# A change to a kernel

A Trainium2 kernel in Tile for eight cores. Each change is traced through the code before it is run; then its result is given, and at the end why.

## The inputs

From the reference program:

~~~python
kernel_name = 'mk_xattn_ffn_d2_seqx_r4_dc2b4e'
~~~

The reference program's inputs, by name, type and shape, before any split over the cores:

~~~text
x: bfloat16 [8, 256, 256]
ctx_1024: bfloat16 [8, 256, 256]
L0_xattn_Wq: bfloat16 [256, 256]
L0_xattn_bq: bfloat16 [256]
L0_xattn_Wk: bfloat16 [256, 256]
L0_xattn_bk: bfloat16 [256]
L0_xattn_Wv: bfloat16 [256, 256]
L0_xattn_bv: bfloat16 [256]
L0_xattn_Wo: bfloat16 [256, 256]
L0_xattn_bo: bfloat16 [256]
L0_ffn_router_weight: bfloat16 [8, 256]
L0_ffn_w1: bfloat16 [8, 512, 256]
L0_ffn_w2: bfloat16 [8, 256, 256]
L1_xattn_Wq: bfloat16 [256, 256]
L1_xattn_bq: bfloat16 [256]
L1_xattn_Wk: bfloat16 [256, 256]
L1_xattn_bk: bfloat16 [256]
L1_xattn_Wv: bfloat16 [256, 256]
L1_xattn_bv: bfloat16 [256]
L1_ffn_router_w: bfloat16 [8, 256]
L1_ffn_actor_w1: bfloat16 [50, 256]
L1_ffn_actor_b1: bfloat16 [50]
L1_ffn_actor_w2: bfloat16 [6, 50]
L1_ffn_actor_b2: bfloat16 [6]
L1_ffn_gate_w: bfloat16 [8, 672, 256]
L1_ffn_up_w: bfloat16 [8, 672, 256]
L1_ffn_down_w: bfloat16 [8, 256, 672]
~~~

## The kernel

This version passes the check below.

~~~python
import concourse.bass as bass
from concourse import mybir
from concourse.masks import make_identity
BF = mybir.dt.bfloat16
H16 = mybir.dt.float16
F = mybir.dt.float32
A = mybir.ActivationFunctionType
AX = mybir.AxisListType
OP = mybir.AluOpType
EPS = 1e-5
RG = [list(range(8))]
def input_shard_spec():
    b = ("core_a", "core_b", "hbm")
    return {"x": (b, None, None), "ctx_1024": (b, None, None)}
def kernel(tc, ins, outs):
    nc = tc.nc
    from contextlib import ExitStack
    with ExitStack() as es:
        cst = es.enter_context(tc.sbuf_pool(name="cst", bufs=1))
        class Stream:
            pass
        S = []
        for t in range(2):
            st = Stream()
            st.t = t
            st.wk = es.enter_context(tc.sbuf_pool(name=f"wk{t}", bufs=1))
            st.wk4 = es.enter_context(tc.sbuf_pool(name=f"wq{t}", bufs=4))
            st.wk8 = es.enter_context(tc.sbuf_pool(name=f"wr{t}", bufs=7))
            st.lg = es.enter_context(tc.psum_pool(name=f"plg{t}", bufs=1))
            S.append(st)
        U = [es.enter_context(tc.psum_pool(name=f"pun{i}", bufs=1)) for i in range(4)]
        tr = es.enter_context(tc.psum_pool(name="ptr", bufs=1))
        pfl = es.enter_context(tc.psum_pool(name="pfl", bufs=1))
        es.enter_context(tc.manual_schedule())
        busy = [None, None]
        used = [0, 0, 0, 0, 0]
        def bank(pool, name, dt=F, own2=False):
            if isinstance(pool, int):
                own = [0, 1] if pool == 0 else [2, 3]
                if busy[1 - pool] is None and not own2:
                    own = [0, 1, 2, 3]
                i = min(own, key=lambda j: used[j])
                used[4] += 1
                used[i] = used[4]
                pool = U[i]
            return pool.tile([128, 512 if dt == F else 1024], dt, tag="b", name=name)
        def full(name):
            ap = ins[name]
            return ap[tuple(slice(None) for _ in ap.shape)]
        def fl2(ap):
            return ap.rearrange("p a b -> p (a b)")
        W = {}
        P0, P1 = "L0_xattn_", "L1_xattn_"
        def mkw(key, eng):
            W[key] = cst.tile([128, 3, 256], BF, name=key)
            eng.memset(W[key][:, 2, :], 0.0)
        def loadw(key, bias, eng, eng2):
            t = W[key]
            eng.dma_start(out=t[:, 0:2, :], in_=full(key).rearrange("(k p) n -> p k n", p=128))
            eng2.dma_start(out=t[0:1, 2, :], in_=full(bias).unsqueeze(0))
        ident1 = cst.tile([128, 1], H16, name="ident1")
        nc.gpsimd.memset(ident1[:], 1.0)
        zer = cst.tile([128, 128], H16, name="zer")
        nc.vector.memset(zer[:], 1.0)
        flb = [None]
        def fill(n, cols=128):
            if flb[0] == "off":
                return
            if flb[0] is None:
                flb[0] = bank(pfl, "flb")
            for _ in range(n):
                nc.tensor.matmul(flb[0][:, 0:cols], zer[:], zer[:, 0:cols], start=True, stop=True, skip_group_check=True)
        ident = cst.tile([128, 128], H16, name="ident")
        make_identity(nc, ident[:])
        xb = cst.tile([128, 2, 256], BF, name="xb")
        ctxT = cst.tile([128, 2, 256], BF, name="ctxT")
        nc.sync.dma_start_transpose(out=ctxT[:], in_=full("ctx_1024").rearrange("o s h -> (o s) h"))
        nc.scalar.dma_start(out=xb[:], in_=full("x").rearrange("o (t p) h -> p (o t) h", p=128))
        VA = {}
        for l in range(2):
            S[l].qb = cst.tile([128, 4, 4, 128], H16, name=f"qb{l}")
            nc.vector.memset(S[l].qb[:].rearrange("p a b c -> p (a b c)"), 0.0)
            VA[l] = cst.tile([128, 2, 16, 17], H16, name=f"VA{l}")
            nc.gpsimd.memset(VA[l][:, :, :, 16:17], 1.0)
        for k in ("Wk", "Wq", "Wv", "Wo"):
            mkw(P0 + k, nc.gpsimd)
        loadw(P0 + "Wk", P0 + "bk", nc.scalar, nc.gpsimd)
        loadw(P0 + "Wq", P0 + "bq", nc.scalar, nc.gpsimd)
        loadw(P0 + "Wv", P0 + "bv", nc.sync, nc.gpsimd)
        loadw(P0 + "Wo", P0 + "bo", nc.sync, nc.gpsimd)
        ones = cst.tile([128, 256], BF, name="ones")
        mhalf = cst.tile([128, 1], F, name="mhalf")
        nc.vector.memset(mhalf[:], -0.5)
        QW, KW, KT = {}, {}, {}
        for l in range(2):
            KW[l] = cst.tile([128, 3, 16, 32], BF, name=f"WkP{l}")
            QW[l] = cst.tile([128, 3, 16, 32], BF, name=f"WqP{l}")
        nc.vector.memset(KW[0][:], 0.0)
        nc.vector.memset(QW[0][:], 0.0)
        nc.vector.memset(ones[:], 1.0)
        w1T, w2T, gT, uT, dT = [], [], [], [], []
        w1f = full("L0_ffn_w1").rearrange("e i h -> (e i) h")
        w2f = full("L0_ffn_w2").rearrange("e h i -> (e h) i")
        gf = full("L1_ffn_gate_w").rearrange("e i h -> (e i) h")
        uf = full("L1_ffn_up_w").rearrange("e i h -> (e i) h")
        df = full("L1_ffn_down_w").rearrange("e h i -> (e h) i")
        def ldT(lst, name, shape, src):
            t = cst.tile(shape, BF, name=f"{name}{len(lst)}")
            nc.sync.dma_start_transpose(out=t[:], in_=src)
            lst.append(t)
        for c in range(4):
            ldT(w1T, "w1T", [128, 2, 1024], w1f[c * 1024:(c + 1) * 1024, :])
            if c % 2 == 0:
                ldT(w2T, "w2T", [128, 2, 1024], w2f[c * 512:c * 512 + 1024, :])
        for c in range(4):
            ldT(gT, "gT", [128, 2, 1344], gf[c * 1344:(c + 1) * 1344, :])
            ldT(uT, "uT", [128, 2, 1344], uf[c * 1344:(c + 1) * 1344, :])
            ldT(dT, "dT", [128, 5, 512], df[c * 512:(c + 1) * 512, 0:640])
        def prep_pads(l, eng, nm):
            dst = (KW if nm == "k" else QW)[l]
            eng.tensor_copy(dst[:, :, :, 0:16], W[f"L{l}_xattn_W{nm}"][:].rearrange("p k (h d) -> p k h d", d=16))
            eng.memset(dst[0:1, 2, :, 16:17], 4.0 if nm == "k" else (-3.0, -4.0)[l])
        def kv_k(l, pool, gp, dve=False):
            if gp == 0:
                KT[l] = cst.tile([128, 4, 256], H16, name=f"KT{l}")
            pt = bank(pool, "kps")
            for gi in range(2):
                g = gp * 2 + gi
                for k in range(3):
                    nc.tensor.matmul(pt[:, gi * 256:(gi + 1) * 256], fl2(KW[l][:, k, 4 * g:4 * g + 4, :]), ctxT[:, k, :] if k < 2 else ones[:], start=(k == 0), stop=(k == 2))
                    if gi * 3 + k < 5:
                        yield
            o = fl2(KT[l][:, 2 * gp:2 * gp + 2, :])
            if dve:
                nc.vector.tensor_scalar(out=o, in0=pt[:], scalar1=0.25, scalar2=None, op0=OP.mult)
            else:
                nc.scalar.activation(o, pt[:], A.Copy, scale=0.25)
            yield
        def kv_v(l, pool):
            va = VA[l]
            pt = bank(pool, "vps")
            for kb in range(2):
                for k in range(3):
                    nc.tensor.matmul(pt[:, kb * 256:(kb + 1) * 256], ctxT[:, k, kb * 128:(kb + 1) * 128] if k < 2 else ones[:, 0:128], W[f"L{l}_xattn_Wv"][:, k, :], start=(k == 0), stop=(k == 2))
                    if kb * 3 + k < 5:
                        yield
            nc.vector.tensor_copy(va[:, :, :, 0:16], pt[:].rearrange("p (k h d) -> p k h d", k=2, d=16))
            yield
        def kv1():
            flb[0] = "off"
            for gp in range(2):
                yield from kv_k(1, pfl, gp, True)
                for _ in range(3):
                    yield
            yield from kv_v(1, pfl)
            flb[0] = None
            yield
            prep_router()
            yield
        tab = ["exp"]
        tiny = cst.tile([128, 1], F, name="tiny")
        def table(name):
            if tab[0] != name:
                nc.scalar.activation(tiny[:], mhalf[:], A.Exp if name == "exp" else A.Silu)
                tab[0] = name
        def evac(o, i, dve):
            if dve:
                nc.vector.tensor_copy(o, i)
            else:
                nc.scalar.activation(o, i, A.Copy)
        rcs = cst.tile([128, 2, 2, 16], F, name="rcs")
        flag = cst.tile([1, 1], mybir.dt.int32, name="flag")
        def safe():
            ok = cst.tile([128, 2, 2, 16], F, name="ok")
            okl = cst.tile([128, 2, 2, 16], F, name="okl")
            for l, lo, hi in ((0, 0.005, 6e4), (1, 0.005, 6e4)):
                nc.vector.tensor_scalar(out=okl[:, l], in0=rcs[:, l], scalar1=1 / hi, scalar2=None, op0=OP.is_gt)
                nc.vector.scalar_tensor_tensor(out=ok[:, l], in0=rcs[:, l], scalar=1 / lo, in1=okl[:, l], op0=OP.is_lt, op1=OP.mult)
            yield
            om = cst.tile([128, 1], F, name="om")
            nc.vector.tensor_reduce(out=om[:], in_=ok[:].rearrange("p a b c -> p (a b c)"), axis=AX.X, op=OP.min)
            omh = cst.tile([128, 1], H16, name="omh")
            nc.vector.tensor_copy(omh[:], om[:])
            yield
            flb[0] = "off"
            fp = bank(pfl, "flagps")
            nc.tensor.matmul(fp[0:1, 0:1], omh[:], ident1[:], start=True, stop=True)
            yield
            nc.vector.tensor_scalar(out=flag[:], in0=fp[0:1, 0:1], scalar1=-1.0, scalar2=128.0, op0=OP.mult, op1=OP.add)
            yield
        def g_max(l, s):
            nm = s.wk.tile([128, 16, 32], H16, name="nm")
            nc.vector.memset(nm[:], 0.0)
            q1 = s.wk.tile([128, 512], F, name="q1")
            nc.vector.tensor_copy(q1[:], s.qps[:])
            for h in range(16):
                sb = bank(s.t, "smax")
                nc.tensor.matmul(sb[:, 0:256], s.qb[:, h % 4, h // 4, :], KT[l][:, h // 4, :], start=True, stop=True)
                nc.vector.tensor_reduce(out=nm[:, h, 16:17], in_=sb[:, 0:256], axis=AX.X, op=OP.max, negate=True)
                yield 0.6
            pt = bank(tr, "nmT", H16)
            for g in range(4):
                nc.tensor.transpose(pt[:, g * 128:(g + 1) * 128], fl2(nm[:, 4 * g:4 * g + 4, :]), ident[:])
            nc.vector.tensor_tensor(out=q1[:], in0=q1[:], in1=pt[:, 0:512], op=OP.add)
            spread(s, q1, True)
            yield 0.6
        trb = [False]
        def take():
            while trb[0]:
                yield 0.15
            trb[0] = True
        def g_ln(s, src, tag, dve=False, tb=None):
            wk = s.wk
            st = wk.tile([128, 6], F, name="st")
            mv = wk.tile([128, 2], F, name="mv")
            nc.vector.bn_stats(st[:], src)
            yield 0.45
            nc.vector.bn_aggr(mv[:], st[:])
            rstd = wk.tile([128, 1], F, name="rstd")
            nc.vector.tensor_scalar(out=mv[:, 1:2], in0=mv[:, 1:2], scalar1=EPS, scalar2=None, op0=OP.add)
            nc.gpsimd.tensor_tensor(out=rstd[:], in0=mv[:, 1:2], in1=mhalf[:], op=OP.pow)
            yield 1.15
            xn = wk.tile([128, 256], H16, name="xn")
            nc.vector.tensor_scalar(out=xn[:], in0=src, scalar1=mv[:, 0:1], scalar2=rstd[:], op0=OP.subtract, op1=OP.mult)
            yield 0.45
            if tb is None:
                yield from take()
            pt = bank(tb or tr, "xTps", H16)
            for k in range(2):
                nc.tensor.transpose(pt[:, k * 128:(k + 1) * 128], xn[:, k * 128:(k + 1) * 128], ident[:])
            yield 0.3
            s.hT = wk.tile([128, 2, 128], H16, name="hT" + tag)
            evac(fl2(s.hT[:]), pt[:, 0:256], dve)
            if tb is None:
                trb[0] = False
            yield 0.4
        def spread(s, ps, dve):
            for j in range(4):
                r = slice(32 * j, 32 * j + 32)
                evac(s.qb[r, j, :, :].rearrange("p g t -> p (g t)"), ps[r, 0:512], j % 2 == 0 if dve is None else dve)
        def g_q(l, s, dve=None):
            yield from take()
            qps = bank(tr, "qps")
            for g in range(4):
                for k in range(3):
                    nc.tensor.matmul(qps[:, g * 128:(g + 1) * 128], fl2(QW[l][:, k, 4 * g:4 * g + 4, :]), s.hT[:, k, :] if k < 2 else ones[:, 0:128], start=(k == 0), stop=(k == 2))
            s.qps = qps
            yield 0.9
            spread(s, qps, dve)
            trb[0] = False
            yield 1.3
        def g_attn(l, s, ahead, side=None, npc=3):
            ops = s.ops = bank(s.lg, "ops")
            sbs = {}
            def scores(b):
                g, kb = b // 2, b % 2
                sb = sbs[b] = bank(s.t, "st", own2=(l == 1))
                nc.tensor.matmul(sb[:].rearrange("p (j t) -> p j t", j=4), KT[l][:, g, kb * 128:(kb + 1) * 128], s.qb[:, :, g, :], start=True, stop=True)
            for b in range(ahead):
                scores(b)
            yield 0.4
            Es = {}
            def av(b):
                g, kb = b // 2, b % 2
                for j in range(4):
                    h = 4 * g + j
                    nc.tensor.matmul(ops[:, h * 17:h * 17 + 17], Es[b][:, j, :], VA[l][:, kb, h, :], start=(b == 0 and j == 0), stop=(kb == 1), skip_group_check=True)
            for b in range(8):
                Es[b] = s.wk4.tile([128, 4, 128], H16, name="E")
                nc.scalar.activation(fl2(Es[b][:]), sbs[b][:], A.Exp)
                if b:
                    av(b - 1)
                if b + ahead < 8:
                    scores(b + ahead)
                elif busy[1 - s.t] is None:
                    fill(4)
                if side is not None:
                    for _ in range(npc):
                        if next(side, "end") == "end":
                            fill(1)
                elif busy[1 - s.t] is None:
                    fill(2)
                yield 0.5
            for _ in side or ():
                pass
            if busy[1 - s.t] is None:
                fill(6)
            av(7)
            yield 0.3
        def g_norm(l, s, src, dve=False):
            wk = s.wk
            ov = s.ops[:, 0:272].rearrange("p (h d) -> p h d", d=17)
            rc = rcs[:, l, s.t, :]
            nc.vector.reciprocal(rc, ov[:, :, 16])
            yield 0.3
            rcb = rc.unsqueeze(2).to_broadcast([128, 16, 16])
            xo = wk.tile([128, 256], F, name=f"xo{l}")
            cx = wk.tile([128, 256], H16 if l == 0 else F, name=f"cx{l}")
            nc.vector.tensor_tensor(out=cx[:].rearrange("p (h d) -> p h d", d=16), in0=ov[:, :, 0:16], in1=rcb, op=OP.mult)
            if l == 0:
                yield 0.5
                yield from take()
                pt = bank(tr, "cTps", H16)
                for k in range(2):
                    nc.tensor.transpose(pt[:, k * 128:(k + 1) * 128], cx[:, k * 128:(k + 1) * 128], ident[:])
                yield 0.3
                cT = wk.tile([128, 2, 128], H16, name="cT")
                evac(fl2(cT[:]), pt[:, 0:256], dve)
                trb[0] = False
                yield 0.4
                yield from take()
                po = bank(tr, "wops")
                for k in range(3):
                    nc.tensor.matmul(po[:, 0:256], cT[:, k, :] if k < 2 else ones[:, 0:128], W["L0_xattn_Wo"][:, k, :], start=(k == 0), stop=(k == 2))
                yield 0.5
                nc.vector.tensor_tensor(out=xo[:], in0=po[:, 0:256], in1=src, op=OP.add)
                trb[0] = False
                yield 0.5
            else:
                nc.vector.tensor_tensor(out=xo[:], in0=cx[:], in1=src, op=OP.add)
                yield 0.8
            s.x = xo[:]
        rT, aT, dL = [], {}, []
        tri = cst.tile([128, 8, 8], F, name="tri")
        rwn = cst.tile([8, 2, 256], BF, name="rwn")
        aw1n = cst.tile([50, 256], BF, name="aw1n")
        aw2n = cst.tile([6, 50], BF, name="aw2n")
        dn = cst.tile([128, 2, 8, 32], BF, name="dn")
        identb = cst.tile([128, 128], BF, name="identb")
        b1z = cst.tile([128, 56], BF, name="b1z")
        def loads2():
            g = nc.gpsimd
            g.dma_start(out=rwn[:, 0, :], in_=full("L0_ffn_router_weight"))
            g.dma_start(out=rwn[:, 1, :], in_=full("L1_ffn_router_w"))
            g.dma_start(out=aw1n[:], in_=full("L1_ffn_actor_w1"))
            g.dma_start(out=aw2n[:], in_=full("L1_ffn_actor_w2"))
            for k in "kvq":
                mkw(P1 + "W" + k, g)
                loadw(P1 + "W" + k, P1 + "b" + k, g, g)
            g.memset(tri[:], 0.0)
            for e in range(1, 8):
                g.memset(tri[:, e, 0:e], 1.0)
            g.memset(KW[1][:], 0.0)
            prep_pads(1, g, "k")
            g.memset(QW[1][:], 0.0)
            g.memset(b1z[:], 0.0)
        def loads3():
            g = nc.gpsimd
            prep_pads(1, g, "q")
            for b in range(2):
                g.dma_start(out=dn[:, b], in_=df[:, 640:672].rearrange("(e b p) i -> b p e i", b=2, p=128)[b])
            g.dma_start(out=b1z[0:1, 0:50], in_=full("L1_ffn_actor_b1").unsqueeze(0))
            g.dma_start(out=b1z[0:1, 50:56], in_=full("L1_ffn_actor_b2").unsqueeze(0))
        def prep_router():
            pt = bank(pfl, "rwps", BF)
            for l in range(2):
                for k in range(2):
                    nc.tensor.transpose(pt[:, (2 * l + k) * 8:(2 * l + k) * 8 + 8], rwn[:, l, k * 128:(k + 1) * 128], identb[0:8, 0:8])
            for k in range(2):
                nc.tensor.transpose(pt[:, 64 + 64 * k:64 + 64 * k + 50], aw1n[:, k * 128:(k + 1) * 128], identb[0:50, 0:50])
            nc.tensor.transpose(pt[0:50, 256:262], aw2n[:], identb[0:6, 0:6])
            r = cst.tile([128, 4, 8], BF, name="rT")
            nc.vector.tensor_copy(fl2(r[:]), pt[:, 0:32])
            rT.append(r)
            a1 = cst.tile([128, 2, 50], BF, name="a1T")
            nc.vector.tensor_copy(a1[:], pt[:, 64:192].rearrange("p (k a) -> p k a", k=2)[:, :, 0:50])
            a2 = cst.tile([50, 6], BF, name="a2T")
            nc.vector.tensor_scalar(out=a2[:], in0=pt[0:50, 256:262], scalar1=0.5, scalar2=None, op0=OP.mult)
            aT["1"], aT["2"] = a1, a2
        def prep_dl():
            flb[0] = None
            pt = bank(pfl, "dlps", BF)
            for gq in range(2):
                for b in range(2):
                    nc.tensor.transpose(pt[:, (gq * 2 + b) * 128:(gq * 2 + b) * 128 + 128], fl2(dn[:, b, 4 * gq:4 * gq + 4, :]), identb[:])
            d = cst.tile([128, 2, 256], BF, name="dL")
            nc.vector.tensor_copy(fl2(d[:]), pt[:, 0:512])
            dL.append(d)
        def bcast(s):
            sch = s.wk.tile([128, 8], H16, name="sch")
            nc.vector.tensor_copy(sch[:], s.sc[:])
            yield
            sb8 = s.wk.tile([128, 8, 128], H16, name="sb8")
            for hf in range(2):
                bp = bank(s.lg, "bps")
                for ei in range(4):
                    nc.tensor.matmul(bp[:, ei * 128:(ei + 1) * 128], sch[:, hf * 4 + ei:hf * 4 + ei + 1].to_broadcast([128, 128]), ident[:], start=True, stop=True)
                nc.scalar.activation(fl2(sb8[:, hf * 4:hf * 4 + 4, :]), bp[:], A.Copy)
                yield
            return sb8
        def g_router(l, s):
            wk, hT = s.wk, s.hT
            lp = bank(s.lg, "lps")
            for k in range(2):
                nc.tensor.matmul(lp[:, 0:8], hT[:, k, :], rT[0][:, 2 * l + k, :], start=(k == 0), stop=(k == 1))
            lg = wk.tile([128, 8], F, name="lg")
            nc.vector.tensor_copy(lg[:], lp[:, 0:8])
            yield
            if l == 1:
                ap = bank(s.lg, "aps")
                for k in range(2):
                    nc.tensor.matmul(ap[0:50, 0:128], aT["1"][:, k, :], hT[:, k, :], start=(k == 0), stop=False)
                nc.tensor.matmul(ap[0:50, 0:128], b1z[:, 0:50], ones[:, 0:128], start=False, stop=True)
            m8 = wk.tile([128, 1], F, name="m8")
            nc.vector.tensor_reduce(out=m8[:], in_=lg[:], axis=AX.X, op=OP.max)
            gt = wk.tile([128, 8, 8], F, name="gt")
            eq = wk.tile([128, 8, 8], F, name="eq")
            lj = lg[:].unsqueeze(1).to_broadcast([128, 8, 8])
            le = lg[:].unsqueeze(2).to_broadcast([128, 8, 8])
            nc.vector.tensor_tensor(out=eq[:], in0=lj, in1=le, op=OP.is_equal)
            nc.vector.tensor_tensor(out=gt[:], in0=lj, in1=le, op=OP.is_gt)
            nc.gpsimd.tensor_tensor(out=eq[:], in0=eq[:], in1=tri[:], op=OP.mult)
            nc.gpsimd.tensor_tensor(out=gt[:], in0=gt[:], in1=eq[:], op=OP.add)
            ld = wk.tile([128, 8], F, name="ld")
            nc.vector.tensor_scalar(out=ld[:], in0=lg[:], scalar1=m8[:], scalar2=None, op0=OP.subtract)
            yield
            th = wk.tile([128, 8], F, name="th")
            nc.scalar.activation(th[:], ld[:], A.Tanh, scale=0.5)
            if l == 1:
                ax = wk.tile([50, 128], F, name="ax")
                nc.vector.tensor_copy(ax[:], ap[0:50, 0:128])
                a2 = wk.tile([50, 128], F, name="a2")
                nc.gpsimd.tensor_tensor(out=a2[:], in0=ax[:], in1=ax[:], op=OP.mult)
                nc.gpsimd.tensor_scalar(out=a2[:], in0=a2[:], scalar1=0.044715, scalar2=1.0, op0=OP.mult, op1=OP.add)
                nc.gpsimd.tensor_tensor(out=a2[:], in0=a2[:], in1=ax[:], op=OP.mult)
            yield
            dd = wk.tile([128, 8], F, name="dd")
            rk = wk.tile([128, 8], F, name="rk")
            nc.vector.tensor_scalar(out=dd[:], in0=th[:], scalar1=-1.0, scalar2=1.0, op0=OP.mult, op1=OP.add)
            nc.vector.tensor_reduce(out=rk[:], in_=gt[:], axis=AX.X, op=OP.add)
            nc.vector.reciprocal(dd[:], dd[:])
            yield
            ex = wk.tile([128, 8], F, name="ex")
            nc.vector.scalar_tensor_tensor(out=ex[:], in0=th[:], scalar=1.0, in1=dd[:], op0=OP.add, op1=OP.mult)
            cb = wk.tile([128, 8], F, name="cb")
            sm = wk.tile([128, 1], F, name="sm")
            rsm = wk.tile([128, 1], F, name="rsm")
            sc = wk.tile([128, 8], F, name="sc")
            if l == 0:
                yield
                nc.vector.scalar_tensor_tensor(out=cb[:], in0=rk[:], scalar=1.5, in1=ex[:], op0=OP.is_lt, op1=OP.mult)
                yield
                nc.vector.tensor_reduce(out=sm[:], in_=cb[:], axis=AX.X, op=OP.add)
                nc.vector.reciprocal(rsm[:], sm[:])
                nc.vector.tensor_scalar(out=sc[:], in0=cb[:], scalar1=rsm[:], scalar2=None, op0=OP.mult)
                s.sc = sc
                s.sb8 = yield from bcast(s)
                return
            nc.scalar.activation(a2[:], a2[:], A.Tanh, scale=0.7978845608028654)
            yield
            nc.vector.tensor_reduce(out=sm[:], in_=ex[:], axis=AX.X, op=OP.add)
            ag = wk.tile([50, 128], H16, name="ag")
            nc.vector.scalar_tensor_tensor(out=ag[:], in0=a2[:], scalar=1.0, in1=ax[:], op0=OP.add, op1=OP.mult)
            al = wk.tile([128, 8], F, name="al")
            nc.gpsimd.memset(al[:], -1e30)
            nc.vector.reciprocal(rsm[:], sm[:])
            yield
            ap = bank(s.lg, "alps")
            nc.tensor.matmul(ap[:, 0:6], ag[:], aT["2"][:], start=True, stop=False)
            nc.tensor.matmul(ap[:, 0:6], ones[:, 0:128], b1z[:, 50:56], start=False, stop=True)
            yield
            nc.vector.tensor_scalar(out=al[:, 0:6], in0=ap[:, 0:6], scalar1=-30.0, scalar2=30.0, op0=OP.max, op1=OP.min)
            yield
            mx = wk.tile([128, 8], F, name="mx")
            mi = wk.tile([128, 8], mybir.dt.uint32, name="mi")
            nc.vector.max(mx[:], al[:])
            nc.vector.max_index(mi[:], mx[:], al[:])
            yield
            kf = wk.tile([128, 1], F, name="kf")
            nc.vector.tensor_copy(kf[:], mi[:, 0:1])
            nc.vector.scalar_tensor_tensor(out=cb[:], in0=rk[:], scalar=kf[:], in1=ex[:], op0=OP.is_le, op1=OP.mult)
            nc.vector.tensor_scalar(out=sc[:], in0=cb[:], scalar1=rsm[:], scalar2=None, op0=OP.mult)
            s.sc = sc
            sb8 = yield from bcast(s)
            scr = wk.tile([128, 8, 32], H16, name="scr")
            nc.gpsimd.tensor_copy(scr[:], sc[:].unsqueeze(2).to_broadcast([128, 8, 32]))
            yield
            yield
            bp = bank(s.lg, "bp")
            for gq in range(2):
                nc.tensor.matmul(bp[:, gq * 128:gq * 128 + 128], fl2(scr[:, 4 * gq:4 * gq + 4, :]), ident[:], start=True, stop=True)
            yield
            s.sbc = wk.tile([128, 256], H16, name="sbc")
            nc.scalar.activation(s.sbc[:], bp[:, 0:256], A.Copy)
            s.sb8 = sb8
        def mgu(l, e, b):
            if l == 0:
                c = (e % 2) * 512 + b * 128
                w = w1T[e // 2]
                return [w[:, k, c:c + 128] for k in range(2)], [w[:, k, c + 256:c + 384] for k in range(2)], w2T[e // 4][:, b, (e % 4) * 256:(e % 4) * 256 + 256]
            c, ei = e // 2, e % 2
            o = ei * 672 + b * 128
            return [gT[c][:, k, o:o + 128] for k in range(2)], [uT[c][:, k, o:o + 128] for k in range(2)], dT[c][:, b, ei * 256:ei * 256 + 256]
        def sig(s_, ps, tanh):
            s = s_.wk4.tile([128, 256], H16, name="s")
            if not tanh:
                nc.scalar.activation(s[:], ps[:, 0:256], A.Silu)
            else:
                nc.scalar.activation(s[:], ps[:, 0:256], A.Tanh, scale=0.5)
            return s, ps, tanh
        def mul(s_, spt):
            s, ps, tanh = spt
            a = s_.wk8.tile([128, 256], H16, name="a")
            if not tanh:
                nc.vector.tensor_tensor(out=a[:], in0=s[:], in1=ps[:, 256:512], op=OP.mult)
            else:
                p = s_.wk4.tile([128, 256], H16, name="p")
                nc.vector.scalar_tensor_tensor(out=p[:], in0=s[:], scalar=1.0, in1=ps[:, 0:256], op0=OP.add, op1=OP.mult)
                nc.vector.scalar_tensor_tensor(out=a[:], in0=p[:], scalar=0.5, in1=ps[:, 256:512], op0=OP.mult, op1=OP.mult)
            return a
        def g_units(l, s, dst):
            hT, src = s.hT, s.x
            rg = g_router(l, s)
            next(rg)
            nbk = 2 if l == 0 else 5
            s.sc = s.sb8 = None
            blocks = [(e, b) for e in range(8) for b in range(nbk)]
            nu = len(blocks) // 2
            As, wss, sg = {}, {}, {}
            todo, pend = [], []
            y = []
            def scale(u, eng=nc.gpsimd):
                a, e0, e1 = As[u], blocks[2 * u][0], blocks[2 * u + 1][0]
                sb = s.sb8[:, e0:e0 + 1, :].to_broadcast([128, 2, 128]) if e0 == e1 else s.sb8[:, e0:e1 + 1, :]
                a2 = s.wk8.tile([128, 2, 128], H16, name="a2s")
                eng.tensor_tensor(out=a2[:], in0=a[:].rearrange("p (b t) -> p b t", b=2), in1=sb, op=OP.mult)
                As[u] = a2
            def down(u):
                if not y:
                    y.append(bank(s.lg, "y"))
                for ii in range(2):
                    nc.tensor.matmul(y[0][:, 0:256], As[u][:, ii, :], wss[u][ii][2], start=(u == 0 and ii == 0), stop=(l == 0 and u == nu - 1 and ii == 1))
            for u in range(nu):
                ps = bank(s.t, "gu")
                ws = wss[u] = [mgu(l, *blocks[2 * u + ii]) for ii in range(2)]
                for wi in range(2):
                    for ii in range(2):
                        c = wi * 256 + ii * 128
                        for k in range(2):
                            nc.tensor.matmul(ps[:, c:c + 128], ws[ii][wi][k], hT[:, k, :], start=(k == 0), stop=(k == 1))
                sg[u] = sig(s, ps, tab[0] == "exp")
                if u:
                    As[u - 1] = mul(s, sg[u - 1])
                next(rg, None)
                for _ in range(2):
                    if pend and (len(pend) > 2 or len(todo) > 4):
                        down(pend.pop(0))
                if s.sb8 is not None:
                    for _ in range(2):
                        if len(todo) > 0:
                            scale(todo[0])
                            pend.append(todo.pop(0))
                if u:
                    todo.append(u - 1)
                yield 0.65
                if s.sb8 is None:
                    next(rg, None)
            As[nu - 1] = mul(s, sg[nu - 1])
            todo.append(nu - 1)
            for _ in rg:
                pass
            if l == 1:
                ps = bank(s.t, "gul")
                for gq in range(2):
                    for ei in range(4):
                        e = 4 * gq + ei
                        c, o = e // 2, (e % 2) * 672 + 640
                        r = slice(32 * ei, 32 * ei + 32)
                        for wi, w in enumerate((gT, uT)):
                            sl = slice(wi * 256 + gq * 128, wi * 256 + gq * 128 + 128)
                            for k in range(2):
                                nc.tensor.matmul(ps[r, sl], w[c][:, k, o:o + 32], hT[:, k, :], start=(k == 0), stop=(k == 1), tile_position=(0, 32 * ei), skip_group_check=True)
                a = mul(s, sig(s, ps, tab[0] == "exp"))
            for u in todo:
                scale(u, nc.vector)
                pend.append(u)
            if l == 1:
                a2 = s.wk.tile([128, 256], H16, name="aL")
                nc.vector.tensor_tensor(out=a2[:], in0=a[:], in1=s.sbc[:], op=OP.mult)
            for u in pend:
                down(u)
            if l == 1:
                for gq in range(2):
                    nc.tensor.matmul(y[0][:, 0:256], a2[:, gq * 128:gq * 128 + 128], dL[0][:, gq, :], start=False, stop=(gq == 1))
            nc.vector.tensor_tensor(out=dst, in0=y[0][:, 0:256], in1=src, op=OP.add)
            s.x = dst
            yield 0.8
        mine = cst.tile([128, 2, 256], BF, name="mine")
        every = cst.tile([128, 8, 512], BF, name="every")
        def wide(s, g):
            busy[s.t] = "wide"
            yield from g
            busy[s.t] = None
        def chain(s, g):
            for d in g:
                if busy[1 - s.t] is None:
                    fill(int(NFC * d))
                yield d
        NFC = 10
        def seg(*gens):
            clk = [0.0] * len(gens)
            live = [True] * len(gens)
            while live[0]:
                i = min((i for i in range(len(gens)) if live[i]), key=lambda i: clk[i])
                try:
                    clk[i] += next(gens[i])
                except StopIteration:
                    live[i] = False
        def cat(*gens):
            for g in gens:
                yield from g() if callable(g) else g
        def slow(g):
            for _ in g:
                yield 1.5
        def do(f):
            def g():
                f()
                return
                yield
            return g
        A_, B_ = S
        fill(70)
        lnA, lnB = g_ln(A_, xb[:, 0, :], "a", True), g_ln(B_, xb[:, 1, :], "a", True, B_.lg)
        next(lnA)
        next(lnB)
        next(lnA)
        next(lnB)
        prep_pads(0, nc.vector, "k")
        next(lnA)
        for _ in kv_k(0, U[0], 0):
            pass
        next(lnA)
        next(lnA)
        prep_pads(0, nc.vector, "q")
        for _ in kv_k(0, U[1], 1):
            pass
        next(lnB)
        for _ in kv_v(0, U[2]):
            pass
        for _ in g_q(0, A_):
            pass
        loads2()
        next(lnB)
        next(lnB)
        nc.vector.tensor_copy(identb[:], ident[:])
        fill(8)
        def rest():
            for _ in range(2):
                yield
            prep_router()
        x2 = [s.wk.tile([128, 256], F, name="x2") for s in S]
        g = wide(A_, g_attn(0, A_, 3))
        next(g)
        for _ in g_q(0, B_, True):
            pass
        for _ in g:
            pass
        ca = cat(lambda: chain(A_, g_norm(0, A_, xb[:, 0, :], True)), lambda: chain(A_, g_ln(A_, A_.x, "m", True)))
        cb_ = wide(B_, g_attn(0, B_, 3, kv1(), 4))
        seg(cb_, ca)
        table("silu")
        loads3()
        cb_ = cat(lambda: chain(B_, g_norm(0, B_, xb[:, 1, :])), lambda: chain(B_, g_ln(B_, B_.x, "m")))
        seg(ca, cb_)
        ua = wide(A_, g_units(0, A_, x2[0][:]))
        seg(ua, cb_)
        for _ in cb_:
            pass
        ca = cat(lambda: chain(A_, g_ln(A_, A_.x, "a")), do(lambda: table("exp")), lambda: chain(A_, g_q(1, A_)), lambda: wide(A_, g_attn(1, A_, 2)),
                 lambda: chain(A_, g_norm(1, A_, A_.x)), do(prep_dl), lambda: chain(A_, g_ln(A_, A_.x, "m")))
        ub = wide(B_, g_units(0, B_, x2[1][:]))
        seg(ub, ca)
        cb_ = cat(lambda: chain(B_, g_ln(B_, B_.x, "a")), lambda: chain(B_, g_q(1, B_)), lambda: wide(B_, g_attn(1, B_, 2)),
                  do(lambda: table("silu")), lambda: chain(B_, g_norm(1, B_, B_.x)), lambda: chain(B_, g_ln(B_, B_.x, "m")))
        seg(ca, cb_)
        ua = wide(A_, g_units(1, A_, mine[:, 0, :]))
        sf = safe()
        seg(cb_, ua)
        ub = wide(B_, g_units(1, B_, mine[:, 1, :]))
        seg(ub, ua, slow(sf))
        for _ in ua:
            pass
        fv = nc.values_load(flag[0:1, 0:1], min_val=0, max_val=128)
        with tc.If(fv > 0):
            busy[0] = busy[1] = "again"
            tab[0] = "exp"
            for s in S:
                s.x = xb[:, s.t, :]
                for l in range(2):
                    dst = x2[s.t][:] if l == 0 else mine[:, s.t, :]
                    for f in (lambda: g_ln(s, s.x, "a"), lambda: g_q(l, s), lambda: g_max(l, s), lambda: g_attn(l, s, 1),
                              lambda: g_norm(l, s, s.x), lambda: g_ln(s, s.x, "m"), lambda: g_units(l, s, dst)):
                        for _ in f():
                            pass
        mf = mine[:].rearrange("p t h -> p (t h)")
        with tc.collective(replica_groups=RG, shared_outs=[every[:]], sems=1) as cc:
            (recv,) = cc.sems
            inc = cc.remote_dma_broadcast_einops(every[:], mf, remote_sem=recv, repeat="R p f -> S p R f")
            cc.wait_inc(recv, inc, acquire=[every[:]])
        o = outs[0][:, :, :].rearrange("r (t p) h -> p r t h", p=128)
        ev = every[:].rearrange("p r (t h) -> p r t h", t=2)
        for t in range(2):
            (nc.sync if t == 0 else nc.scalar).dma_start(out=o[:, :, t, :], in_=ev[:, :, t, :])
~~~

## The check

Each version is built for the chip and then run in the instruction-level simulator with its race detector on. The run must end, and the outputs must be finite and agree with the reference within bounds. A version can fail by a data race, a semaphore race, a deadlock, NaN or inf, wrong values, a read of memory that it has not written, or a refusal by the build. The simulator fills memory that was never written with NaN and refuses most reads of bytes that still belong to an earlier tile. Tile gives a tile its slot at its first write; tiles of one tag take their slots in the order in which the code first writes them, while other ready work may be reordered; a deadlock over slots is found when the kernel is built. The race detector takes semaphore waits and drains, with what follows from them, as order. Queue order serves between TensorE's matmuls and transposes, except in the row-tile case below; on another engine it does not order a compute instruction's write after an earlier compute instruction's read, whatever the distance. It also counts as data races, when nothing orders them, two engines on one PSUM bank and 32-partition quadrant, reads included; two matmuls from different row tiles of one tiling mode into one bank and quadrant; and two Pool instructions in which different Q7 cores both read or both write the same 16 partitions, the cores being counted from each operand's start partition. A wait on an engine's compute instruction covers its earlier compute instructions. Most reads of SBUF or PSUM bytes last written under another tensor's name are refused, padding included.

## Change 1, to the kernel above

~~~diff
--- before.py
+++ after.py
@@ -50,6 +50,7 @@
         def fl2(ap):
             return ap.rearrange("p a b -> p (a b)")
         W = {}
+        QW, KW, KB = {}, {}, {}
         P0, P1 = "L0_xattn_", "L1_xattn_"
         def mkw(key, eng):
             W[key] = cst.tile([128, 3, 256], BF, name=key)
@@ -78,26 +79,27 @@
         nc.scalar.dma_start(out=xb[:], in_=full("x").rearrange("o (t p) h -> p (o t) h", p=128))
         VA = {}
         for l in range(2):
-            S[l].qb = cst.tile([128, 4, 4, 128], H16, name=f"qb{l}")
-            nc.vector.memset(S[l].qb[:].rearrange("p a b c -> p (a b c)"), 0.0)
             VA[l] = cst.tile([128, 2, 16, 17], H16, name=f"VA{l}")
             nc.gpsimd.memset(VA[l][:, :, :, 16:17], 1.0)
         for k in ("Wk", "Wq", "Wv", "Wo"):
             mkw(P0 + k, nc.gpsimd)
         loadw(P0 + "Wk", P0 + "bk", nc.scalar, nc.gpsimd)
         loadw(P0 + "Wq", P0 + "bq", nc.scalar, nc.gpsimd)
+        QW[0] = cst.tile([128, 3, 16, 32], BF, name="WqP0")
+        nc.gpsimd.memset(QW[0][:], 0.0)
         loadw(P0 + "Wv", P0 + "bv", nc.sync, nc.gpsimd)
         loadw(P0 + "Wo", P0 + "bo", nc.sync, nc.gpsimd)
         ones = cst.tile([128, 256], BF, name="ones")
         mhalf = cst.tile([128, 1], F, name="mhalf")
         nc.vector.memset(mhalf[:], -0.5)
-        QW, KW, KT = {}, {}, {}
         for l in range(2):
             KW[l] = cst.tile([128, 3, 16, 32], BF, name=f"WkP{l}")
-            QW[l] = cst.tile([128, 3, 16, 32], BF, name=f"WqP{l}")
+            if l == 1:
+                QW[l] = cst.tile([128, 3, 16, 32], BF, name="WqP1")
+            KB[l] = cst.tile([128, 4, 4, 256], H16, name=f"KB{l}")
         nc.vector.memset(KW[0][:], 0.0)
-        nc.vector.memset(QW[0][:], 0.0)
         nc.vector.memset(ones[:], 1.0)
+        nc.vector.memset(KB[0][:].rearrange("p a b c -> p (a b c)"), 0.0)
         w1T, w2T, gT, uT, dT = [], [], [], [], []
         w1f = full("L0_ffn_w1").rearrange("e i h -> (e i) h")
         w2f = full("L0_ffn_w2").rearrange("e h i -> (e h) i")
@@ -121,8 +123,6 @@
             eng.tensor_copy(dst[:, :, :, 0:16], W[f"L{l}_xattn_W{nm}"][:].rearrange("p k (h d) -> p k h d", d=16))
             eng.memset(dst[0:1, 2, :, 16:17], 4.0 if nm == "k" else (-3.0, -4.0)[l])
         def kv_k(l, pool, gp, dve=False):
-            if gp == 0:
-                KT[l] = cst.tile([128, 4, 256], H16, name=f"KT{l}")
             pt = bank(pool, "kps")
             for gi in range(2):
                 g = gp * 2 + gi
@@ -130,11 +130,17 @@
                     nc.tensor.matmul(pt[:, gi * 256:(gi + 1) * 256], fl2(KW[l][:, k, 4 * g:4 * g + 4, :]), ctxT[:, k, :] if k < 2 else ones[:], start=(k == 0), stop=(k == 2))
                     if gi * 3 + k < 5:
                         yield
-            o = fl2(KT[l][:, 2 * gp:2 * gp + 2, :])
+            yield
+            kt = S[0].wk.tile([128, 2, 256], H16, name="kt")
             if dve:
-                nc.vector.tensor_scalar(out=o, in0=pt[:], scalar1=0.25, scalar2=None, op0=OP.mult)
+                nc.vector.tensor_scalar(out=fl2(kt[:]), in0=pt[:], scalar1=0.25, scalar2=None, op0=OP.mult)
             else:
-                nc.scalar.activation(o, pt[:], A.Copy, scale=0.25)
+                nc.scalar.activation(fl2(kt[:]), pt[:], A.Copy, scale=0.25)
+            yield
+            for j in range(4):
+                r = slice(32 * j, 32 * j + 32)
+                eng = nc.gpsimd if l == 1 else nc.vector
+                eng.tensor_copy(KB[l][r, 2 * gp:2 * gp + 2, j, :], kt[r, :, :])
             yield
         def kv_v(l, pool):
             va = VA[l]
@@ -144,6 +150,7 @@
                     nc.tensor.matmul(pt[:, kb * 256:(kb + 1) * 256], ctxT[:, k, kb * 128:(kb + 1) * 128] if k < 2 else ones[:, 0:128], W[f"L{l}_xattn_Wv"][:, k, :], start=(k == 0), stop=(k == 2))
                     if kb * 3 + k < 5:
                         yield
+            yield
             nc.vector.tensor_copy(va[:, :, :, 0:16], pt[:].rearrange("p (k h d) -> p k h d", k=2, d=16))
             yield
         def kv1():
@@ -183,7 +190,7 @@
             nc.vector.tensor_copy(omh[:], om[:])
             yield
             flb[0] = "off"
-            fp = bank(pfl, "flagps")
+            fp = bank(tr, "flagps")
             nc.tensor.matmul(fp[0:1, 0:1], omh[:], ident1[:], start=True, stop=True)
             yield
             nc.vector.tensor_scalar(out=flag[:], in0=fp[0:1, 0:1], scalar1=-1.0, scalar2=128.0, op0=OP.mult, op1=OP.add)
@@ -191,18 +198,17 @@
         def g_max(l, s):
             nm = s.wk.tile([128, 16, 32], H16, name="nm")
             nc.vector.memset(nm[:], 0.0)
-            q1 = s.wk.tile([128, 512], F, name="q1")
-            nc.vector.tensor_copy(q1[:], s.qps[:])
+            q1 = s.q1
             for h in range(16):
                 sb = bank(s.t, "smax")
-                nc.tensor.matmul(sb[:, 0:256], s.qb[:, h % 4, h // 4, :], KT[l][:, h // 4, :], start=True, stop=True)
+                nc.tensor.matmul(sb[:, 0:256], q1[:, h // 4, :], KB[l][:, h // 4, h % 4, :], start=True, stop=True)
                 nc.vector.tensor_reduce(out=nm[:, h, 16:17], in_=sb[:, 0:256], axis=AX.X, op=OP.max, negate=True)
                 yield 0.6
             pt = bank(tr, "nmT", H16)
             for g in range(4):
                 nc.tensor.transpose(pt[:, g * 128:(g + 1) * 128], fl2(nm[:, 4 * g:4 * g + 4, :]), ident[:])
-            nc.vector.tensor_tensor(out=q1[:], in0=q1[:], in1=pt[:, 0:512], op=OP.add)
-            spread(s, q1, True)
+            s.q1 = s.wk.tile([128, 4, 128], H16, name="q2")
+            nc.vector.tensor_tensor(out=fl2(s.q1[:]), in0=fl2(q1[:]), in1=pt[:, 0:512], op=OP.add)
             yield 0.6
         trb = [False]
         def take():
@@ -234,28 +240,25 @@
             if tb is None:
                 trb[0] = False
             yield 0.4
-        def spread(s, ps, dve):
-            for j in range(4):
-                r = slice(32 * j, 32 * j + 32)
-                evac(s.qb[r, j, :, :].rearrange("p g t -> p (g t)"), ps[r, 0:512], j % 2 == 0 if dve is None else dve)
-        def g_q(l, s, dve=None):
+        def g_q(l, s, dve=False):
             yield from take()
             qps = bank(tr, "qps")
             for g in range(4):
                 for k in range(3):
                     nc.tensor.matmul(qps[:, g * 128:(g + 1) * 128], fl2(QW[l][:, k, 4 * g:4 * g + 4, :]), s.hT[:, k, :] if k < 2 else ones[:, 0:128], start=(k == 0), stop=(k == 2))
-            s.qps = qps
             yield 0.9
-            spread(s, qps, dve)
+            s.q1 = s.wk.tile([128, 4, 128], H16, name="q1")
+            evac(fl2(s.q1[:]), qps[:], dve)
             trb[0] = False
-            yield 1.3
+            yield 0.7
         def g_attn(l, s, ahead, side=None, npc=3):
             ops = s.ops = bank(s.lg, "ops")
             sbs = {}
             def scores(b):
                 g, kb = b // 2, b % 2
                 sb = sbs[b] = bank(s.t, "st", own2=(l == 1))
-                nc.tensor.matmul(sb[:].rearrange("p (j t) -> p j t", j=4), KT[l][:, g, kb * 128:(kb + 1) * 128], s.qb[:, :, g, :], start=True, stop=True)
+                for j in range(4):
+                    nc.tensor.matmul(sb[:, j * 128:(j + 1) * 128], KB[l][:, g, j, kb * 128:(kb + 1) * 128], s.q1[:, g, :], start=True, stop=True)
             for b in range(ahead):
                 scores(b)
             yield 0.4
@@ -382,7 +385,9 @@
             yield
             sb8 = s.wk.tile([128, 8, 128], H16, name="sb8")
             for hf in range(2):
-                bp = bank(s.lg, "bps")
+                if hf == 1 and flb[0] != "off":
+                    flb[0] = None
+                bp = bank(pfl if hf else s.lg, "bps")
                 for ei in range(4):
                     nc.tensor.matmul(bp[:, ei * 128:(ei + 1) * 128], sch[:, hf * 4 + ei:hf * 4 + ei + 1].to_broadcast([128, 128]), ident[:], start=True, stop=True)
                 nc.scalar.activation(fl2(sb8[:, hf * 4:hf * 4 + 4, :]), bp[:], A.Copy)
@@ -651,6 +656,7 @@
         x2 = [s.wk.tile([128, 256], F, name="x2") for s in S]
         g = wide(A_, g_attn(0, A_, 3))
         next(g)
+        nc.vector.memset(KB[1][:].rearrange("p a b c -> p (a b c)"), 0.0)
         for _ in g_q(0, B_, True):
             pass
         for _ in g:
~~~

### Trace

1. Hunks in the diff's order.
 - `QW, KW, KB` now declared early.
 - The `qb{l}` tiles and their Vector memsets go. `QW[0]` is created early and zeroed on `nc.gpsimd`. `KB[l]`, [128,4,4,256] fp16, arrives, and `KB[0]` is zeroed on Vector.
 - `kv_k`: `KT` goes. `kt` [128,2,256] comes from `S[0].wk` with one slot. Four copies follow, into 32-partition rows of `KB[l]`, on Pool for l=1 and on Vector for l=0. Yields are added.
 - `kv_v`: one more yield.
 - `safe`: `flagps` moves from `pfl` to `tr`.
 - `g_max`, `g_q`: `q1` becomes fp16 [128,4,128], `q2` is new, and `spread` is gone.
 - `scores`: four 128-column matmuls instead of one of 512.
 - `bcast`: the second half uses `pfl`.
 - `KB[1]` is zeroed on Vector after the first step of A's attention.

2. Score arithmetic. `KB[l][:, g, j, :]` is zero except rows 32j to 32j+31, which hold head 4g+j. With `q1[:, g, :]` moving, the product is [128 keys, 128 tokens] for that head, in columns 128j to 128j+127. That is the layout `Es[b][:, j, :]` expects. Row 32j+16 holds 4.0·0.25 = 1 in K and -3 or -4 in q, so the shift is kept. Four `start=True` matmuls in one bank each clear bits, and nothing accumulates across them. Values hold.

3. Is every row of `KB` written before a score reads it? `KB[0]` is memset during set-up and then copied for gp=0 (g 0,1) and gp=1 (g 2,3). `KB[1]` is memset before `g_q(0, B_, True)`, while `kv1` runs only later as the side generator. `kt` is written whole by one instruction. `q1` is written whole, [128,512]. Closed by those memsets.

4. SBUF space, per partition. The `cst` tiles:
 - 7 W 10752, KW and QW 12288, KB 16384
 - w1T 16384, w2T 8192, gT 21504, uT 21504, dT 20480
 - `every` 8192, VA 2176
 - the small tiles, padded to 32 bytes, 9728

 These sum to 147584. One stream has `wk` 15712, `wq` 8192 and `wr` 7168, which is 31072. Two streams make 62144, and `kt` adds 1024. The total is 210752. The Trainium skill's SBUF page gives about 208 KiB usable, or 212992. About 2 KiB remain, so it fits by this count.

5. PSUM slots. Does `bcast` on `pfl` strand a tile that is read later? It sets `flb[0] = None` first, and the matmuls and the ACT copy are emitted with no yield between them. The next `fill` takes a fresh tile behind that copy. In `safe`, `flagps` sits on `tr` across one yield. At that point only `g_units` generators run, and they never take `tr`. `flb` is "off" from there on. No cycle.

6. `kt` has one slot. The gp=1 write on Vector must wait for the four gp=0 copies, which are already emitted. No cycle. `q1` is rewritten for l=1 only after all l=0 scores are emitted. Closed.

7. Pool copies. `eng.tensor_copy(KB[l][r, 2 * gp:2 * gp + 2, j, :], kt[r, :, :])` with l=1 runs on GpSimd with r starting at 0, 32, 64 and 96. Cores are counted from the operand's start, so for j=1 core 0 takes partitions 32-47 and core 1 takes 48-63. In a 128-partition Pool instruction, partitions 32-47 belong to core 2. The printed Pool compute instructions of the old kernel start at partition 0, so this mismatch is new. The question is which neighbours on Pool are unordered with these copies.

8. When the copies are emitted. A `kv_k` takes 8 `next` calls: 6 matmuls, `kt`, copies. In `kv1`, gp=0 writes `kt` at call 7 and copies at 8. Three more yields take calls 9-11, gp=1 runs from call 12, writes `kt` at 18 and copies at 19. With `npc` 4, attention trip b makes calls 4b+1 to 4b+4. So gp=0 copies fall in b=1 and gp=1 copies in b=4.

9. Clocks in `seg(cb_, ca)`. `cb_` does its first scores at 0 and trip b at 0.4+0.5b, so b=4 runs at 2.4 and b=5 at 2.9. `ca` runs `g_norm`: 0.3+0.5+0.3+0.4+0.5+0.5 = 2.5. Then `g_ln` does `bn_stats` at 2.5, and at 2.95 `bn_aggr`, the EPS add and `nc.gpsimd.tensor_tensor(out=rstd[:], ..., op=OP.pow)`. On Pool the order is gp=0 copies, gp=1 copies, then this pow over 128 partitions.

10. Is the pow ordered after the gp=1 copies? It waits for Vector's EPS add on `mv`. For that to cover the copies, some Vector instruction after them must have waited on them. From 2.4 to 2.95 Vector does the `xo`-fed `bn_stats`, `bn_aggr` and the EPS add. Their inputs are A's `xo`, `st` and `mv`, and the reused slots were last touched in the earlier layer norm. None touches `kt` or `KB[1]`. The slot wait on `kt` that covered gp=0 has no counterpart for gp=1, since there is no third `kt`. The first reader of `KB[1]` is a layer-1 score, much later. So no printed data dependence orders the pow after those copies.

11. Queue order does not serve either. The Trainium skill's GPSIMD page says consecutive Pool instructions are not a barrier between Q7 cores, and each core goes on as soon as its own share is done. Core 0 may still be copying j=3, partitions 96-111, while core 6 runs the pow on the same partitions: both read there (`kt` against `mv`) and both write there (`KB[1]` against `rstd`). The check counts this pair by partitions, and it is stated for reads as well as writes, so different bytes do not excuse it.

12. A second pair on the earlier side. `loads2` ends with `g.memset(QW[1][:], 0.0)` and `g.memset(b1z[:], 0.0)`, after `prep_pads(1, g, "k")`. The gp=0 copies wait on `kt`, hence on the matmuls, hence on that prep, which is earlier than the two memsets. So that chain leaves them uncovered. Full-width writes by core 2 against j=1's core 0 form the same kind of pair.

13. Other operands. Pool copies touch only SBUF, so there is no PSUM rule. Vector copies for l=0 start both operands in the same quadrant. The `q2` add has one PSUM input. `QW[0]`'s Pool memset precedes a tracked Vector copy.

14. Weighing. Values, slots and space close, the space narrowly. The Pool copies at partition offsets 32, 64 and 96 beside full-width Pool instructions are unordered by any printed dependence and match a listed data race. The remaining doubt is whether the builder puts a wait between Pool instructions whose cores differ, which no printed line shows. The forecast is a data race on Pool, first met around `kv1`.

Verdict before the run: it fails with a data race (chance of passing: 30 in 100).

### Result

The version passed the check.

## Why change 1 passed

A near version deadlocked:

~~~text
concourse.bass_interp.DeadlockException: Deadlock detected!
Tile bps_1995 (needed by I-1996, InstMatmult from kernel.py::392) is waiting for a slot of tag 'b' of pool 'pfl' (bufs=1); all of that tag's slots are held by flagps_1973.
If the tiles on a line above must be live at the same time, raise bufs= for their tag or give some of them another tag.
Core 0, ins I-1997, InstMatmult from kernel.py::392 deadlocked waiting for instruction I-1996, InstMatmult from kernel.py::392 to start in instruction I-1997
Core 0, ins I-1998, InstMatmult from kernel.py::392 deadlocked waiting for instruction I-1997, InstMatmult from kernel.py::392 to start in instruction I-1998
[cut]
~~~

From that version to this one:

~~~diff
--- before.py
+++ after.py
@@ -191,5 +191,5 @@
             yield
             flb[0] = "off"
-            fp = bank(pfl, "flagps")
+            fp = bank(tr, "flagps")
             nc.tensor.matmul(fp[0:1, 0:1], omh[:], ident1[:], start=True, stop=True)
             yield
~~~

The change moves the second half of `bcast` to `bank(pfl if hf else s.lg, "bps")`, so `pfl`, which has `bufs=1`, gains a user inside the last `g_units` runs. `safe` holds its flag tile across a yield, between the matmul into `fp` and the `tensor_scalar` that reads it.

In `seg(ub, ua, slow(sf))`, `safe` writes `fp` at clock 3.0 and reads it at 4.5. B's router makes calls 2u+2 and 2u+3 in trip u. Call 12, the `hf == 1` half, falls in trip 5, at 3.25, inside that window.

With `fp = bank(pfl, "flagps")`, `bps` would need the only slot while its holder's reader was still to be emitted, under `manual_schedule`. The message names the two tiles: `bps_1995` waits for tag 'b' of `pfl`, held by `flagps_1973`.

`fp = bank(tr, "flagps")` removes the overlap. After `seg(cb_, ua)` has finished B's `g_ln`, only `g_units` code runs beside `safe`, and it takes `pfl`, `s.lg` and the score banks, never `tr`. The rule is from the message: tiles of one tag live together need separate slots.

The Pool copies into `KB[1]` also passed. No printed line names what ordered them; Tile's generated waits are the likely reason.

The trace in hindsight. Steps 11 and 12 went wrong, and step 14 ranked them first. Step 10 recounts correctly that "no printed data dependence orders the pow after those copies", but step 11 makes that a data race. The clocks and call numbers of steps 8 and 9 recount correctly, and the hazard of two Q7 cores on the same 16 partitions is real on trn2. What was assumed is that only a data dependence can make Tile put a wait between two Pool instructions. Step 14 names that doubt, yet the forecast went against the version. The printed code does not settle it; the run reported no race, and likely a generated wait orders the pair. The same holds for step 12's memsets.

Step 5 reached the right closure, that "they never take `tr`", but did not work out why the move was needed: the window from 3.0 to 4.5, with `bps` at 3.25. Counting router calls against `safe`'s yields shows it before a run.

To carry over. When a one-slot PSUM pool gains a user in one interleaved generator, count the clocks at which every other generator holds a tile of that pool across a yield. An absent data dependence between two Pool instructions on different cores is a doubt to weigh, and does not by itself show that Tile leaves them unordered.
